# A change to a kernel

A Trainium2 kernel in raw Bass. Each change is traced through the code before it is run; then its result is given, and at the end why.

## The inputs

From the reference program:

~~~python
kernel_name = 'mk_prb_d1_jaxref_r2_8697a6'
~~~

The reference program's inputs, by name, type and shape:

~~~text
L0_attn_x: float32 [4, 1024, 1024]
L0_attn_Wq: float32 [1024, 1024]
L0_attn_bq: float32 [1024]
L0_attn_Wk: float32 [1024, 1024]
L0_attn_bk: float32 [1024]
L0_attn_Wv: float32 [1024, 1024]
L0_attn_bv: float32 [1024]
L0_attn_Wg: float32 [1024, 1024]
L0_attn_bg: float32 [1024]
L0_attn_Wo: float32 [1024, 1024]
L0_attn_bo: float32 [1024]
L0_attn_gn_w: float32 [1024]
L0_attn_gn_b: float32 [1024]
L0_attn_decay: float32 [16]
L0_ffn_weight: float32 [1024, 1024]
L0_ffn_bias: float32 [1024]
L0_ffn_x_tensor_scale: float32 []
~~~

## The kernel

This version passes the check below. Parts that the changes do not touch are left out, as marked.

~~~python
from contextlib import ExitStack
import numpy as np
import concourse.bass as bass
from concourse import mybir
F32 = mybir.dt.float32
F16 = mybir.dt.float16
BF16 = mybir.dt.bfloat16
I32 = mybir.dt.int32
# ... lines 9 to 15 stand in the diff
HEADS = 16
HD = E // HEADS
PAIRS = HEADS // 2
KT = E // P
HK = KT // 2
GROUP = 512
CH = GROUP // P
GROUPS = BATCH * SEQ // GROUP
VW = HD + 1
SUB = 64
# ... lines 26 to 33 left out
MATS = ("k", "v", "q", "g")
SLICES = 2 * len(MATS)
BATCHES = PAIRS // 2 + 1
# ... lines 37 to 41 left out
START, FIRST, SECOND, MIDDLE, TAIL = range(5)
BODIES = (0, CH, CH, CH * (GROUPS - 2), CH)
PER = {
# ... lines 45 to 50 left out
    "attn_full": (1, 2, 2, 2, 0), "gstats": (0, 2, 2, 2, 0), "within": (0, 2, 2, 2, 0), "normed": (1, 2, 2, 2, 0),
    "gated": (1, 2, 2, 2, 0), "y_ready": (1, 2, 2, 2, 0),
    "xn_ready": (4, 1, 1, 1, 0), "xq_ready": (1, 1, 1, 1, 0),
    "xhi_ready": (8, 1, 1, 1, 0), "xlo_ready": (1, 1, 1, 1, 0), "xT_full": (8, 0, 0, 0, 0), "xnT_ready": (8, 0, 0, 0, 0),
    "f_max": (1, 2, 0, 0, 0),
    "res_biased": (0, 0, 1, 1, 1), "out_ready": (0, 0, 1, 1, 1), "late_full": (0, 0, 0, 0, 2), "late_added": (0, 0, 0, 0, 2), "late_ready": (1, 0, 0, 0, 1),
    "xqf_ready": (0, 0, 2, 0, 0), "xqf_moved": (1, 0, 2, 0, 0), "f_loaded": (0, 2, 2, 0, 0),
    "xq_moved": (1, 1, 1, 1, 0), "x_moved": (1, 2, 2, 2, 0),
# ... lines 59 to 65 stand in the diff
PRIMED_ACT = ("mm0_free", "mm1_free", "t0_free", "t1_free", "normed")
PRIMED_DVE = ("probs_ready", "xq_ready", "f_max", "late_ready")
PRIMED_POOL = ("gated", "y_ready", "xlo_ready")
PRIMED_SP = ("out_stored", "late_stored", "xq_moved", "xqf_moved", "x_moved")
PRIMED = PRIMED_PE + PRIMED_ACT + PRIMED_DVE + PRIMED_POOL + PRIMED_SP
def at(name, phase, body, k):
    unit = 16 if name in DMA else 1
    if phase == START:
        return ((name in PRIMED) + k) * unit
    base = PER[name][START] + sum(PER[name][f] * BODIES[f] for f in range(FIRST, phase))
    return body * (PER[name][phase] * unit) + (base + k) * unit
# ... lines 77 to 82 left out
def run_phase(eng, phase, body):
# ... lines 84 to 90 left out
    else:
        group = {SECOND: 1, TAIL: GROUPS}[phase]
        with eng.Fori(0, BODIES[phase]) as i:
            body(phase, i, group % 2, i, group)
def build(nc, a):
    with ExitStack() as ctx:
        def sb(name, shape, dt=F32):
            return ctx.enter_context(nc.sbuf_tensor(name, shape, dt))
        def bank(name):
            return ctx.enter_context(nc.psum_tensor(name, [P, GROUP], F32))
        xnT = sb("xnT", [P, 2, 2, KT, GROUP], F16)
        yT = sb("yT", [P, 2, 2, PAIRS, GROUP], F16)
        wo = sb("wo", [P, 2, KT, E], F16)
        wf = sb("wf", [P, KT, E], BF16)
        wring = sb("wring", [P, 4, 2, KT, P], F16)
# ... lines 106 to 111 stand in the diff
        lam = sb("lam", [P, PAIRS])
        out_bias = sb("out_bias", [P, E])
        cols = sb("cols", [P, 7])
        maxs = sb("maxs", [P, 53])
        alls = sb("alls", [P, 53])
        found = sb("found", [P, BATCHES, 2, 7])
        back = sb("back", [P, BATCHES, 2, 7])
        up = sb("up", [P, BATCHES, 2, 7])
        down = sb("down", [P, 4, PAIRS])
        kq_down = sb("kq_down", [P, 2])
        o_found = sb("o_found", [P, 3, KT])
        carry = sb("carry", [P, PAIRS, VW])
# ... lines 124 to 128 left out
        gate = sb("gate", [P, 2, GROUP])
# ... lines 130 to 137 left out
        xt = sb("xt", [P, E])
# ... lines 139 to 147 left out
        EXTRA, FMAX = SLICES * BATCHES, SLICES * BATCHES + 5
        col = lambda i: cols[:, i:i + 1]
        extra_max = lambda i: alls[:, EXTRA + i:EXTRA + i + 1]
        x_r6, w_ts, w_r6, ffn_scale, out_scale, y_gain, y_least = (col(i) for i in range(7))
        const = {name: consts[:, first:first + n] for name, (first, n) in CONSTS.items()}
        ident, ages, causal, pos, dec_h, dec_c, left, x_ts = (const[name] for name in (
# ... lines 154 to 157 left out
        mm = [bank("mm0"), bank("mm1")]
        tp = [bank("tp0"), bank("tp1")]
        banks = {"mm0": mm[0], "mm1": mm[1], "t0": tp[0], "t1": tp[1]}
        four = ctx.enter_context(nc.psum_tensor("four", [P, 4, GROUP], F32))
        sc = [four[:, 0], four[:, 1]]
        ao = [four[:, 2], four[:, 3]]
        s = {name: ctx.enter_context(nc.semaphore(name)) for name in PER}
        const_in = ctx.enter_context(nc.semaphore("const_in"))
        bias_in = ctx.enter_context(nc.semaphore("bias_in"))
        raw_in = [ctx.enter_context(nc.semaphore(f"raw_in{c}")) for c in range(SLICES)]
        stored = [ctx.enter_context(nc.semaphore(f"stored{c}")) for c in range(SLICES)]
        bounded = ctx.enter_context(nc.semaphore("bounded"))
        summed = ctx.enter_context(nc.semaphore("summed"))
# ... lines 171 to 177 stand in the diff
        lo_done = ctx.enter_context(nc.semaphore("lo_done"))
        masked = ctx.enter_context(nc.semaphore("masked"))
        ages_scaled = ctx.enter_context(nc.semaphore("ages_scaled"))
        tables = ctx.enter_context(nc.semaphore("tables"))
        x_in = [ctx.enter_context(nc.semaphore(f"x_in{j}")) for j in range(CH)]
        bias_sum = ctx.enter_context(nc.semaphore("bias_sum"))
        pe_turn = ctx.enter_context(nc.semaphore("pe_turn"))
        v_ones = ctx.enter_context(nc.semaphore("v_ones"))
        raw = wf[:].rearrange("p a b -> p (a b)").bitcast(F32), yT[:, 1].rearrange("p a b c -> p (a b c)").bitcast(F32)
        raw = [raw[c // 4][:, c % 4 * E:(c % 4 + 1) * E] for c in range(SLICES)]
        def halves(b, c):
# ... lines 189 to 194 stand in the diff
        late_res = probs[:].rearrange("p a b c -> p (a b c)")
        def increment(bk, k):
            c = k // 2
            if k % 2 == 0:
                return tp[bk][:, c * VW:(c + 1) * VW]
            first = CH * SUB + c % 2 * VW
            return sc[c // 2][:, first:first + VW]
        block = ctx.enter_context(nc.Block())
        def waiter(eng, phase, body):
            return lambda name, k: eng.wait_ge(s[name], at(name, phase, body, k))
        @block.sync
        def _(sp):
            for name in PRIMED_SP:
                sp.sem_inc(s[name], 16)
            def load_raw(b, c):
                if b:
                    sp.wait_ge(lo_done, SLICES * (b - 1) + c + 1)
                src = a["w_o"][c * P:(c + 1) * P, :] if b == BATCHES - 1 else a["w_" + MATS[c % 4]][2 * b + c // 4]
                sp.dma_start(raw[c], src).then_inc(raw_in[c], 16)
            def store_parts(b, c):
                sp.wait_ge(lo_done, SLICES * b + c + 1)
                for r in (0, PAIRS) if b == 0 and c < 4 else (2 * b + c // 4,):
                    sp.dma_start(a["parts"][c % 4, r].rearrange("p (b x) -> p b x", b=2), halves(b, c))\
                      .then_inc(stored[c], 16)
# ... lines 219 to 228 left out
            def body(phase, i, parity, q, group):
                w = waiter(sp, phase, i)
                rows = ds(group * GROUP - GROUP + q * P, P) if phase != FIRST else None
                def load_x(ahead):
                    first = group * GROUP + GROUP + q * P + ahead * P
                    sp.dma_start(xt[:], a["x"][ds(first, P), :]).then_inc(s["x_loaded"], 16)
                def load_f(j):
                    sp.dma_start(ftile[:], a["w_f"][ds(q * (2 * P) + j * P, P), :]).then_inc(s["f_loaded"], 16)
                def load_f_raw(t):
                    if t:
                        sp.wait_ge(s["f_max"], at("f_max", START, 0, t))
# ... lines 240 to 245 left out
                def move_x():
                    sp.dma_start(xqT[:, 1 - parity, ds(q, 1)].rearrange("p a k t -> p (a k) t"), xq[:],
                                 transpose=True).then_inc(s["xq_moved"], 16)
# ... lines 249 to 252 left out
                def load_slice(u, n):
                    w(f"mm{n % 2}_full", mm_use(u, n))
                    if (phase, i, u) == (FIRST, 0, 0):
                        sp.wait_ge(stored[n], 32)
                        sp.wait_ge(lo_done, 4 + n + 1)
                        src, dst = wo[:, :, 4 + n, :], wring[:, n].rearrange("p b k x -> p b (k x)")
                    else:
                        if phase == FIRST:
                            wait_stored(n, q * 2 + u + 1)
                        src = a["parts"][n, ds(q * 2 + u + 1, 1)].rearrange("a p n -> p (a n)")
                        dst = wring[:, n].rearrange("p a b c -> p (a b c)")
                    sp.dma_start(dst, src).then_inc(s["w_" + MATS[n]], 16)
                if phase == TAIL:
# ... lines 266 to 269 left out
                    sp.wait_ge(s["x_loaded"], at("x_loaded", TAIL, 0, 0))
                    sp.dma_start(xt[:], a["out"][ds(q * P, P), :]).then_inc(s["x_loaded"], 16)
                    w("late_ready", 1)
                    sp.dma_start(a["out"][ds(q * P, P), :], xt[:]).then_inc(s["late_stored"], 16)
# ... lines 274 to 276 left out
                if phase == FIRST:
# ... lines 278 to 282 left out
                    def pass_on(slices):
                        for c in slices:
                            if i + 1 < BATCHES - 1:
                                store_parts(i + 1, c)
# ... lines 287 to 308 stand in the diff
                    pass_on(range(4, SLICES))
                    load_slice(1, 2)
                    next_f()
                    load_slice(1, 3)
# ... lines 313 to 315 left out
                if phase == SECOND:
                    w("f_max", 0)
                    load_f(0)
                    load_slice(0, 0)
                    load_slice(0, 1)
                    move_x_parts()
                    load_slice(0, 2)
# ... lines 323 to 336 left out
                for n in range(4):
                    load_slice(0, n)
# ... lines 339 to 341 left out
                for n in range(4):
                    load_slice(1, n)
                w("out_ready", 1)
                sp.dma_start(a["out"][rows, :], res[:]).then_inc(s["out_stored"], 16)
                move_x()
# ... lines 347 to 354 stand in the diff
                sp.wait_ge(s[name], at(name, TAIL, CH, 0))
            sp.wait_ge(s["x_loaded"], at("x_loaded", TAIL, CH, 0))
        @block.gpsimd
        def _(pool):
# ... lines 359 to 361 left out
            nc.gpsimd.tensor_tensor(dmask[:], ages.unsqueeze(1).broadcast_to([P, HEADS, SUB]),
                                    dec_h.unsqueeze(2).broadcast_to([P, HEADS, SUB]), ALU.mult)
# ... lines 364 to 371 stand in the diff
            pool.wait_ge(bias_in, 16 * 2)
            nc.gpsimd.tensor_tensor(out_bias[:], out_bias[:], res[:], ALU.add).then_inc(bias_sum, 1)
            def body(phase, i, parity, q, group):
# ... lines 375 to 379 left out
                def decay_q(u):
                    w("kq_split", 2 * u + 2)
                    factor = qfac[:, ds(q * 2 + u, 1), :].broadcast_to([P, CH, P])
# ... lines 383 to 385 left out
                def gate_y(u):
# ... lines 387 to 389 left out
                    hi, lo = (yT[:, parity, j, ds(q * 2 + u, 1), :].rearrange("p a t -> p (a t)") for j in range(2))
                    nc.gpsimd.tensor_tensor(hi, gn[:], gate[:, u], ALU.mult)
                    nc.gpsimd.tensor_tensor(gate[:, u], gn[:], gate[:, u], ALU.mult).then_inc(s["gated"], 1)
                    w("gated", u + 1)
                    nc.gpsimd.tensor_tensor(lo, gate[:, u], hi, ALU.subtract).then_inc(s["y_ready"], 1)
                def x_lo():
                    w("xhi_ready", 1)
                    nc.gpsimd.tensor_tensor(xhl[:, 1], xt[:], xhl[:, 0], ALU.subtract).then_inc(s["xlo_ready"], 1)
# ... lines 398 to 405 left out
                    return
                split(1, kT[:], kparts)
# ... lines 408 to 417 stand in the diff
                split(4, qT[:, 1], qparts)
                decay_q(1)
                gate_y(0)
                if phase == SECOND:
                    add_biases()
                gate_y(1)
            for phase in (FIRST, SECOND, MIDDLE, TAIL):
                run_phase(pool, phase, body)
        @block.scalar
        def _(act):
# ... lines 428 to 440 left out
            def square(b, slices):
                for c in slices:
# ... lines 443 to 448 stand in the diff
            def scale_of(b, c):
                return o_up[:, c:c + 1] if b == BATCHES - 1 else up[:, b, c // 4, c % 4:c % 4 + 1]
            def split_hi(b, slices):
                act.wait_ge(scales, b + 2 if b else slices[0] // 4 + 1)
                for c in slices:
                    nc.scalar.activation(halves(b, c)[:, 0], raw[c], ACT.Copy, scale=scale_of(b, c)).then_inc(hi_done, 1)
            w = waiter(act, START, 0)
            square(0, range(0, 4))
# ... lines 457 to 459 left out
            split_hi(0, range(0, 4))
            square(0, range(4, SLICES))
            split_hi(0, range(4, SLICES))
            def body(phase, i, parity, q, group):
# ... lines 464 to 467 left out
                def evacuate(u, n):
                    use = mm_use(u, n)
                    w(f"mm{n % 2}_full", use)
                    dst = (kT[:], vT[:], qT[:, u], gate[:, u])[n]
                    if n == 3:
                        w("y_ready", 0)
                    if n == 0 and u == 1:
                        w("scores_full", 1)
                    if n % 2 == 0:
                        nc.scalar.activation((kparts, None, qparts)[n][:, 0], mm[0][:], ACT.Identity,
                                             bias=bias[:, n, pair(u)], scale=down[:, n, pair(u)])
                    nc.scalar.activation(dst, mm[n % 2][:], ACT.Silu if n == 3 else ACT.Identity,
                                         bias=bias[:, n, pair(u)], scale=down[:, n, pair(u)])\
                      .then_inc(s[f"mm{n % 2}_free"], 1)
                def x_hi():
                    w("x_moved", 0)
                    w("xn_ready", 1)
                    nc.scalar.activation(xhl[:, 0], xt[:], ACT.Copy).then_inc(s["xhi_ready"], 1)
                def decay_k(u):
                    bk, use = uses[f"k{u}"]
                    w(f"t{bk}_full", use)
                    for h in range(2):
                        last = nc.scalar.activation(
                            kn[:, :, h, :], tp[bk][:].rearrange("p (c h d) -> p c h d", c=CH, h=2)[:, :, h, :],
                            ACT.Copy, scale=kfac[:, ds(q * 4 + 2 * u + h, 1)])
                    last.then_inc(s[f"t{bk}_free"], 1)
                def copy_v(u):
                    bk, use = uses[f"v{u}"]
                    w(f"t{bk}_full", use)
                    nc.scalar.activation(v1[:, :, :, 0:HD], tp[bk][:].rearrange("p (c h d) -> p c h d", c=CH, h=2),
                                         ACT.Copy).then_inc(s[f"t{bk}_free"], 1)
                def normalize(u):
                    w("gstats", u + 1)
                    for c in range(CH):
                        for h in range(2):
                            g = h * CH + c
                            last = nc.scalar.activation(
                                work[:, c * P + h * HD:c * P + (h + 1) * HD], ao[h][:, c * VW:c * VW + HD],
                                ACT.Identity, bias=gs[:, 1, g:g + 1], scale=gs[:, 4, g:g + 1])
                    last.then_inc(s["normed"], 1)
                def affine(u, back=0):
                    bk, use = bank_uses(phase)[f"g{u}"]
                    w(f"t{bk}_full", use - 5 * back)
                    w("gated", u - 2 * back)
                    at_pair = ds(q * 2 + 1 + u - 2 * back, 1)
                    nc.scalar.activation(gn[:], tp[bk][:],
                                         ACT.Identity, bias=gnp[:, 1, at_pair], scale=gnp[:, 0, at_pair])\
                      .then_inc(s[f"t{bk}_free"], 1)
# ... lines 516 to 552 stand in the diff
            body(TAIL, 0, 0, 0, GROUPS)
        @block.vector
        def _(dve):
            for name in PRIMED_DVE:
                dve.sem_inc(s[name], 1)
            here = {"phase": START, "body": 0, "n": 0, "scale_n": 0}
            def then(ins):
                here["n"] += 1
                if here["phase"] is None:
                    ins.then_inc(s["scale_step"], 1)
                    dve.wait_ge(s["scale_step"], here["n"])
                else:
                    ins.then_inc(s["step"], 1)
                    dve.wait_ge(s["step"], at("step", here["phase"], here["body"], here["n"]))
# ... lines 567 to 576 left out
            def layernorm(x):
                for h in range(2):
                    last = V.bn_stats(ls[:, 6 * h:6 * h + 6], x[:, h * GROUP:(h + 1) * GROUP])
                then(last)
                V.memset(ls[:, 17:18], 0.0)
                then(V.bn_aggr(ls[:, 12:14], ls[:, 0:12]))
                then(V.tensor_scalar(ls[:, 14:15], ls[:, 13:14], EPS, None, ALU.add))
                rsqrt(ls[:, 15:16], ls[:, 14:15], ls[:, 16:17])
                V.tensor_scalar(x, x, ls[:, 12:13], ls[:, 15:16], ALU.subtract, ALU.mult)\
                 .then_inc(s["xn_ready"], 1)
            def quantize_scales(tile, ts, r6):
                amax, t, e, b, r = (qs[:, j, :] for j in range(5))
                then(V.tensor_reduce(amax, tile[:].rearrange("p (n b) -> p n b", b=BLK), AX_X, ALU.max,
                                     apply_absolute_value=True))
                then(V.tensor_scalar(t, amax, r6, F8_MAX, ALU.mult, ALU.min))
                then(V.tensor_scalar(e.bitcast(I32), t.bitcast(I32), EXP_BITS, None, ALU.bitwise_and))
                then(V.tensor_scalar(e, e, 2.0 ** -6, 1.5 * 2.0 ** 20, ALU.max, ALU.mult))
                then(V.tensor_tensor(t, t, e, ALU.add))
                then(V.tensor_tensor(b, t, e, ALU.subtract))
                then(V.scalar_tensor_tensor(r, b, 0.0, b, ALU.is_equal, ALU.add))
                then(V.tensor_scalar(r, r, ts, None, ALU.mult))
                then(V.reciprocal(r, r))
            def half(tile, h):
                return tile[:, h * GROUP:(h + 1) * GROUP]
            def quantize_half(tile, h, out=xq, done="xq_ready"):
# ... lines 602 to 609 left out
                last = V.tensor_tensor(blocks(half(out, h)), blocks(xa[:]), b, ALU.mult)
                if h:
                    last.then_inc(s[done], 1)
                else:
                    then(last)
            def x_lo(t, j):
                w("xhi_ready", 2 * t + j + 1)
                parts = (xnT[:, 0, i, j * HK:(j + 1) * HK, t * P:(t + 1) * P] for i in range(2))
                hi, lo = parts
                V.tensor_tensor(lo, x_banks[2 * t + j][:].rearrange("p (k t) -> p k t", k=HK), hi, ALU.subtract)\
                 .then_inc(s["xnT_ready"], 1)
            def in_scales(work_of):
                saved = dict(here)
                here.update(phase=None, n=saved["scale_n"])
                work_of()
                n = here["n"]
                here.update(saved)
                here["scale_n"] = n
            def roots(z, sums, number):
                dve.wait_ge(summed, number)
# ... lines 630 to 677 left out
            def split_lo(b, slices):
                for c in slices:
                    dve.wait_ge(hi_done, SLICES * b + c + 1)
                    scale = o_up[:, c:c + 1] if b == BATCHES - 1 else up[:, b, c // 4, c % 4:c % 4 + 1]
                    part = halves(b, c)
                    V.scalar_tensor_tensor(part[:, 1], raw[c], scale, part[:, 0], ALU.mult, ALU.subtract)\
                     .then_inc(lo_done, 1)
            stats = gst[:].rearrange("p a b -> p (a b)")
            mv = ls[:, 0:2 * CH].rearrange("p (t x) -> p t x", x=2)
            var, y, t4 = (ls[:, 8 + 4 * j:12 + 4 * j] for j in range(3))
            dve.wait_ge(const_in, 16)
# ... lines 689 to 695 stand in the diff
            then(V.tensor_scalar(x_r6, x_ts, F4_MAX, None, ALU.mult))
            then(V.reciprocal(x_r6, x_r6))
            for t in range(CH):
                dve.wait_ge(x_in[t], 16)
                for h in range(2):
                    last = V.bn_stats(stats[:, 12 * t + 6 * h:12 * t + 6 * h + 6], xs[t][:, h * GROUP:(h + 1) * GROUP])
            then(last)
            V.memset(ls[:, 19:20], 0.0)
# ... lines 704 to 716 stand in the diff
            dve.wait_ge(tables, 1)
            then(V.tensor_scalar(kfac[:], kfac[:], HD ** -0.5, None, ALU.mult))
            for t in range(CH):
                for j in range(2):
                    x_lo(t, j)
                if t == 1:
                    dve.wait_ge(masked, 1)
                    in_scales(lambda: slice_scales(0, slice(0, 1), 1))
            split_lo(0, range(0, 4))
            in_scales(lambda: slice_scales(0, slice(1, 2), 2))
# ... lines 727 to 735 stand in the diff
                then(V.reciprocal(w_r6, w_r6))
            def body(phase, i, parity, q, group):
                w = waiter(dve, phase, i)
                enter(phase, i)
                uses = bank_uses(phase)
                if phase == TAIL:
                    w("x_loaded", 1)
                    w("late_full", 2)
                    for h in range(2):
                        V.scalar_tensor_tensor(half(xt, h), sc[h], ffn_scale, half(xt, h), ALU.mult, ALU.add)\
# ... lines 746 to 755 left out
                def mask_scores(u):
                    w("scores_full", u + 1)
                    w("attn_full", u)
                    for h in range(2):
                        factor = dmask[:, ds(q * 4 + 2 * u + h, 1), :].broadcast_to([P, CH, SUB])
                        last = V.tensor_tensor(probs[:, h, :, 0:SUB],
                                               sc[h][:, 0:CH * SUB].rearrange("p (c t) -> p c t", c=CH), factor,
                                               ALU.mult)
                    last.then_inc(s["probs_ready"], 1)
                def states(u):
# ... lines 766 to 778 left out
                def group_norm(u):
# ... lines 780 to 783 left out
                    for h in range(2):
                        for c in range(CH):
                            g = h * CH + c
                            last = V.bn_stats(gst[:, g, :], ao[h][:, c * VW:c * VW + HD])
# ... lines 788 to 801 left out
                def find_f_max():
                    for f in f_tiles:
                        dve.wait_ge(s["f_loaded"], at("f_loaded", START, 0, f + 1))
                        V.tensor_reduce(maxs[:, FMAX + f:FMAX + f + 1], ftile[:], AX_X, ALU.max,
                                        apply_absolute_value=True).then_inc(s["f_max"], 1)
                        break
                def scale_batch():
                    if i + 1 < BATCHES - 1:
                        in_scales(lambda: slice_scales(i + 1, slice(0, 2), i + 3))
                    else:
                        in_scales(lambda: output_scales(i + 3))
                def f_half(h):
                    quantize_half(ftile, h, xqf, "xqf_ready")
                def f_scales(j):
# ... lines 816 to 821 stand in the diff
                quantize_scales(xt, x_ts, x_r6)
                w("xq_moved", 0)
                quantize_half(xt, 0)
# ... lines 825 to 856 stand in the diff
                if phase == SECOND:
                    emit_half(w, 1, "mm1", 5)
                    emit_done(w, "mm1_free", 5)
                    f_half(1)
                if phase == MIDDLE:
# ... lines 862 to 868 stand in the diff
                assert here["n"] == PER["step"][phase], (phase, here["n"])
            def emit_half(w, h, bank, use):
                o = half(res, h)
                if h == 0:
                    w("res_biased", 1)
                w(f"{bank}_full", use)
                V.scalar_tensor_tensor(o, banks[bank][:], out_scale, o, ALU.mult, ALU.add)\
                 .then_inc(s[f"{bank}_free"], 1)
            def emit_linear(w, h, bank, use, after="mm0", after_use=None):
# ... lines 878 to 881 left out
                 .then_inc(s[f"{bank}_free"], 1)
            def emit_done(w, name, use):
# ... lines 884 to 890 stand in the diff
        def _(pe):
            for name in PRIMED_PE:
                pe.sem_inc(s[name], 1)
            MM = nc.tensor.matmul
            def sum_slices(b, first, count):
                pe.wait_ge(bounded, SLICES * b + first + count)
                at_batch = slice(SLICES * b + first, SLICES * b + first + count)
                MM(slice_sums[:, first:first + count], ones[:], maxs[:, at_batch], start=True, stop=True)\
# ... lines 899 to 904 stand in the diff
                    for k in range(HK):
                        last = nc.tensor.transpose(x_banks[2 * t + j][:, k * P:(k + 1) * P],
                                                   xs[t][:, (j * HK + k) * P:(j * HK + k + 1) * P], ident)
                    last.then_inc(s["xT_full"], 1)
            pe.wait_ge(ones_set, 1)
            pe.wait_ge(s["xnT_ready"], 1)
            sum_slices(0, 0, 4)
            pe.wait_ge(sums_read, 1)
            sum_slices(0, 4, 4)
            def finish_half(w, parity, q, h, bank, use):
# ... lines 915 to 918 left out
                for k in range(KT):
                    for yj, wj in ((0, 0), (0, 1), (1, 0)):
                        last = MM(out[:], y[:, yj, k, ds(q * P, P)],
                                  wo[:, wj, k, h * GROUP:(h + 1) * GROUP], start=(n == 0), stop=(n == 3 * KT - 1))
                        n += 1
                last.then_inc(s[f"{bank}_full"], 1)
            def linear(out, parity, q, h):
                xs = xqT[:, 1 - parity, ds(q, 1)].rearrange("p a k t -> p (a k) t")
                for k in range(KT):
                    last = MM(out, xs[:, k, :], wf[:, k, h * GROUP:(h + 1) * GROUP],
                              start=(k == 0), stop=(k == KT - 1))
                return last
            def finish_linear(w, parity, q, h, bank, use):
                w(f"{bank}_free", use - 1)
                pe.wait_ge(s["xqf_moved"], at("xqf_moved", MIDDLE, 0, 0))
                linear(banks[bank][:], parity, q, h).then_inc(s[f"{bank}_full"], 1)
            def body(phase, i, parity, q, group, last_g=True):
# ... lines 936 to 939 left out
                def transpose_g(u, back=0):
# ... lines 941 to 943 left out
                    for c in range(CH):
                        last = nc.tensor.transpose(tp[bk][:, c * P:(c + 1) * P], work[:, c * P:(c + 1) * P], ident)
                    last.then_inc(s[f"t{bk}_full"], 1)
                if phase == TAIL:
                    pe.wait_ge(s["xq_moved"], i * 16 + at("xq_moved", TAIL, 0, 1 - CH))
# ... lines 949 to 955 left out
                    pe.wait_ge(s["y_ready"], at("y_ready", TAIL, 0, 0))
# ... lines 957 to 959 left out
                def project(u, n):
# ... lines 961 to 967 left out
                    for k in range(KT):
                        for wj, xj in ((0, 0), (0, 1), (1, 0)):
                            last = MM(mm[n % 2][:], wring[:, n, wj, k, :], xnT[:, parity, xj, k, :],
                                      start=(j == 0), stop=(j == 3 * KT - 1))
                            j += 1
                    last.then_inc(s[f"mm{n % 2}_full"], 1)
                def transpose_kv(u, which, src, evacuated):
# ... lines 975 to 977 left out
                    for c in range(CH):
                        last = nc.tensor.transpose(tp[bk][:, c * P:(c + 1) * P], src[:, c * P:(c + 1) * P], ident)
                    last.then_inc(s[f"t{bk}_full"], 1)
                def scores(u):
                    w("kq_split", 2 * u + 2)
                    w("probs_ready", u)
                    pe.sem_inc(pe_turn, 1)
                    for c in range(CH):
                        for kj, qj in ((0, 0), (0, 1), (1, 0)):
                            for par in range(2):
                                for h in range(2):
                                    r, out = slice(h * HD, (h + 1) * HD), slice(par * SUB, (par + 1) * SUB)
                                    at_t = slice(c * P + par * SUB, c * P + (par + 1) * SUB)
                                    last = MM(sc[h][out, c * SUB:(c + 1) * SUB], kparts[r, kj, at_t],
                                              qparts[r, qj, at_t], start=(kj + qj == 0), stop=(kj == 1))
                    last.then_inc(s["scores_full"], 1)
                def state_increments(u):
# ... lines 995 to 1001 left out
                    for k in range(SUBS):
                        rows, c = slice(k % 2 * SUB, (k % 2 + 1) * SUB), k // 2
                        for h in range(2):
                            last = MM(increment(bk, k)[h * HD:(h + 1) * HD], kn[rows, c, h, :], v1[rows, c, h, :],
                                      start=True, stop=True)
                    last.then_inc(s[f"t{bk}_full"], 1)
                tokens = lambda k: slice(k % 2 * SUB, (k % 2 + 1) * SUB)
                columns = lambda k: slice(k // 2 * VW, (k // 2 + 1) * VW)
                def attend_within(u):
                    w("normed", u)
                    pe.sem_inc(pe_turn, 1)
                    for k in range(SUBS):
                        for h in range(2):
                            last = MM(ao[h][tokens(k), columns(k)], probs[tokens(k), h, k // 2, 0:SUB],
                                      v1[tokens(k), k // 2, h, :], start=(k < 2), stop=False, skip_group_check=True)
                    last.then_inc(s["within"], 1)
                def attend_earlier(u):
# ... lines 1019 to 1023 left out
                    for k in range(1 if parity == 0 else 0, SUBS):
                        for h in range(2):
                            r = slice(h * HD, (h + 1) * HD)
                            last = MM(ao[h][tokens(k), columns(k)], qT[r, u, k * SUB:(k + 1) * SUB], state[r, k],
                                      start=False, stop=True, skip_group_check=True)
                    last.then_inc(s["attn_full"], 1)
                pe.wait_ge(s["xnT_ready"], 2 * CH)
# ... lines 1031 to 1051 stand in the diff
                attend_within(0)
                transpose_kv(1, "k", kT, 0)
                project(1, 2)
                attend_earlier(0)
                transpose_kv(1, "v", vT, 1)
                project(1, 3)
                scores(1)
                if phase == FIRST:
# ... lines 1060 to 1078 left out
            pe.wait_ge(lo_done, SLICES * BATCHES)
# ... lines 1080 to 1083 left out
def kernel(**inputs):
# ... lines 1085 to 1124 left out
    a["parts"] = nc.dram_tensor("parts", (4, PAIRS + 1, P, 2 * KT * P), F16, kind="Internal").ap()
# ... lines 1126 to 1129 left out
~~~

## The check

Each version is built for the chip and then run in the instruction-level simulator with its race detector on. The run must end, and the outputs must be finite and agree with the reference within bounds. A version can fail by a data race, a semaphore race, a deadlock, NaN or inf, wrong values, a read of memory that it has not written, or a refusal by the build. The simulator fills memory that was never written with NaN and refuses most reads of bytes that still belong to an earlier tile. The race detector takes semaphore waits and drains, with what follows from them, as order. Queue order serves between TensorE's matmuls and transposes, except in the row-tile case below; on another engine it does not order a compute instruction's write after an earlier compute instruction's read, whatever the distance. It also counts as data races, when nothing orders them, two engines on one PSUM bank and 32-partition quadrant, reads included; two matmuls from different row tiles of one tiling mode into one bank and quadrant; and two Pool instructions in which different Q7 cores both read or both write the same 16 partitions, the cores being counted from each operand's start partition. A wait on an engine's compute instruction covers its earlier compute instructions. Most reads of SBUF or PSUM bytes last written under another tensor's name are refused, padding included.

## Change 1, to the kernel above

~~~diff
--- before.py
+++ after.py
@@ -9,7 +9,6 @@
 ALU = mybir.AluOpType
 ACT = mybir.ActivationFunctionType
 AX_X = mybir.AxisListType.X
-RMAX = bass.bass_isa.ReduceOp.max
 ds = bass.ds
 P = 128
 BATCH, SEQ, E = 4, 1024, 1024
@@ -59,7 +58,7 @@
     "x_loaded": (1, 1, 1, 1, 1), "res_loaded": (0, 0, 1, 1, 1),
     "out_stored": (1, 0, 1, 1, 1), "late_stored": (1, 0, 0, 0, 1),
     "w_k": (0, 2, 2, 2, 0), "w_v": (0, 2, 2, 2, 0), "w_q": (0, 2, 2, 2, 0), "w_g": (0, 2, 2, 2, 0),
-    "step": (21, 82, 128, 84, 0),
+    "step": (23, 82, 128, 84, 0),
 }
 DMA = {"xq_moved", "xqf_moved", "f_loaded", "x_moved", "x_loaded", "res_loaded", "out_stored", "late_stored", "w_k", "w_v", "w_q", "w_g"}
 PRIMED_PE = ("mm0_full", "mm1_full", "attn_full")
@@ -106,6 +105,7 @@
         xqT = sb("xqT", [P, 2, CH, KT, P], BF16)
         consts = sb("consts", [P, NCONST])
         ones = sb("ones", [P, P])
+        f_row = sb("f_row", [P, P])
         dmask = sb("dmask", [P, HEADS, SUB])
         qfac = sb("qfac", [P, PAIRS, P])
         kfac = sb("kfac", [P, HEADS])
@@ -171,7 +171,9 @@
         sums_read = ctx.enter_context(nc.semaphore("sums_read"))
         ones_set = ctx.enter_context(nc.semaphore("ones_set"))
         row_max = ctx.enter_context(nc.semaphore("row_max"))
-        all_max = ctx.enter_context(nc.semaphore("all_max"))
+        row_turned = ctx.enter_context(nc.semaphore("row_turned"))
+        f_spread = ctx.enter_context(nc.semaphore("f_spread"))
+        f_turned = ctx.enter_context(nc.semaphore("f_turned"))
         scales = ctx.enter_context(nc.semaphore("scales"))
         s["scale_step"] = ctx.enter_context(nc.semaphore("scale_step"))
         hi_done = ctx.enter_context(nc.semaphore("hi_done"))
@@ -189,6 +191,10 @@
             if b == 0 and c < 4:
                 return wring[:, c].rearrange("p b k x -> p b (k x)")
             return wo[:, :, c, :]
+        NEXTRA = FMAX - EXTRA
+        spread = gate[:].rearrange("p a b -> p (a b)")[:, 0:NEXTRA * P]
+        turned = four[:, 0:2].rearrange("p b x -> p (b x)")[:, 0:NEXTRA * P]
+        f_max_turned = ao[0][:, CH * VW:CH * VW + P]
         slice_sums = ao[0][:, GROUP - SLICES:GROUP]
         xs = [xt[:], probs[:].rearrange("p a b c -> p (a b c)"), ftile[:], qT[:].rearrange("p a b -> p (a b)")]
         x_banks = [four[:, 2], four[:, 3], four[:, 0], four[:, 1], tp[0], tp[1], mm[0], mm[1]]
@@ -287,22 +293,26 @@
                             if i + 2 < BATCHES:
                                 load_raw(i + 2, c)
                     for n in range(2):
+                        if i == 0:
+                            load_raw(1, 4 + n)
                         load_slice(0, n)
-                        if i == 0:
-                            store_parts(0, 4 + n)
-                            load_raw(1, 4 + n)
+                    if i == 0:
+                        load_raw(1, 6)
+                        load_raw(1, 7)
                     next_f()
                     load_slice(0, 2)
+                    if i == 0:
+                        for c in range(4, SLICES):
+                            store_parts(0, c)
                     move_x_parts()
+                    load_slice(0, 3)
+                    if i > 0:
+                        pass_on(range(0, 4))
                     w("xq_ready", 1)
                     move_x()
                     load_x(1)
-                    load_slice(0, 3)
                     if i == 0:
-                        for n in (2, 3):
-                            store_parts(0, 4 + n)
-                            load_raw(1, 4 + n)
-                    pass_on(range(0, 4))
+                        pass_on(range(0, 4))
                     load_slice(1, 0)
                     load_slice(1, 1)
                     next_f()
@@ -347,8 +357,8 @@
             sp.wait_ge(s["xT_full"], at("xT_full", START, 0, 2))
             sp.dma_start(xt[:], a["x"][GROUP:GROUP + P, :]).then_inc(s["x_loaded"], 16)
             for c in range(4):
+                load_raw(1, c)
                 store_parts(0, c)
-                load_raw(1, c)
             for phase in (FIRST, SECOND, MIDDLE, TAIL):
                 run_phase(sp, phase, body)
             for name in ("out_stored", "late_stored", "w_k", "w_v", "w_q", "w_g"):
@@ -364,8 +374,6 @@
             nc.gpsimd.tensor_tensor(qfac[:], pos.unsqueeze(1).broadcast_to([P, PAIRS, P]),
                                     dec_c.unsqueeze(2).broadcast_to([P, PAIRS, P]), ALU.mult)\
               .then_inc(ages_scaled, 1)
-            pool.wait_ge(row_max, 1)
-            nc.gpsimd.partition_all_reduce(alls[:, EXTRA:FMAX], maxs[:, EXTRA:FMAX], P, RMAX).then_inc(all_max, 1)
             pool.wait_ge(tables, 1)
             nc.gpsimd.tensor_tensor(dmask[:], dmask[:], causal.unsqueeze(1).broadcast_to([P, HEADS, SUB]),
                                     ALU.mult).then_inc(masked, 1)
@@ -408,10 +416,6 @@
                 split(2, qT[:, 0], qparts)
                 decay_q(0)
                 x_lo()
-                if phase == FIRST and i == CH - 1:
-                    pool.wait_ge(s["f_max"], at("f_max", SECOND, 0, 0))
-                    nc.gpsimd.partition_all_reduce(alls[:, FMAX:FMAX + KT], maxs[:, FMAX:FMAX + KT],
-                                                   P, RMAX).then_inc(all_max, 1)
                 split(3, kT[:], kparts)
                 if phase == MIDDLE:
                     add_biases()
@@ -443,6 +447,8 @@
                     act.wait_ge(raw_in[c], 16 * (b + 1))
                     if b:
                         act.wait_ge(stored[c], 16 * (b if c >= 4 else b + 1))
+                    if b == 1 and c >= 4:
+                        act.wait_ge(s["w_" + MATS[c - 4]], 16)
                     at_slice = SLICES * b + c
                     nc.scalar.activation(halves(b, c)[:, 0].bitcast(BF16), raw[c], ACT.Square,
                                          accum_out=maxs[:, at_slice:at_slice + 1]).then_inc(bounded, 1)
@@ -516,37 +522,65 @@
                 if phase == TAIL:
                     affine(1, 1)
                     return
-                first = phase == FIRST and i == 0
-                later = phase == FIRST and i > 0
-                if later:
-                    square(i + 1, range(0, 4))
+                if phase == FIRST:
+                    first_group(evacuate, affine, x_hi, copy_v, decay_k, normalize, i)
+                    return
                 evacuate(0, 0)
                 evacuate(0, 1)
-                if not first:
-                    affine(1, 1)
+                affine(1, 1)
                 x_hi()
-                if later:
-                    square(i + 1, range(4, SLICES))
                 evacuate(0, 2)
                 copy_v(0)
                 decay_k(0)
-                if later:
-                    split_hi(i + 1, range(0, 4))
                 evacuate(0, 3)
-                if first:
-                    square(1, range(0, SLICES))
                 evacuate(1, 0)
                 evacuate(1, 1)
                 decay_k(1)
-                if first:
-                    split_hi(1, range(0, 4))
-                if phase == FIRST:
-                    split_hi(i + 1, range(4, SLICES))
                 evacuate(1, 2)
                 copy_v(1)
                 normalize(0)
                 evacuate(1, 3)
                 affine(0)
+                normalize(1)
+            def first_group(evacuate, affine, x_hi, copy_v, decay_k, normalize, i):
+                hi = lambda *slices: split_hi(i + 1, slices)
+                if i == 1:
+                    square(2, range(0, SLICES))
+                evacuate(0, 0)
+                evacuate(0, 1)
+                if i:
+                    affine(1, 1)
+                x_hi()
+                if i:
+                    hi(0, 1)
+                evacuate(0, 2)
+                copy_v(0)
+                decay_k(0)
+                if i:
+                    hi(2, 3)
+                else:
+                    square(1, range(0, 4))
+                evacuate(0, 3)
+                if i:
+                    hi(4, 5, 6, 7)
+                else:
+                    square(1, range(4, SLICES))
+                evacuate(1, 0)
+                evacuate(1, 1)
+                decay_k(1)
+                if i == 0:
+                    hi(0, 1, 2, 3)
+                evacuate(1, 2)
+                copy_v(1)
+                if i == 0:
+                    hi(4, 5, 6, 7)
+                elif i + 2 < BATCHES:
+                    square(i + 2, range(0, 4))
+                normalize(0)
+                evacuate(1, 3)
+                affine(0)
+                if 0 < i < BATCHES - 2:
+                    square(i + 2, range(4, SLICES))
                 normalize(1)
             for phase in (FIRST, SECOND, MIDDLE):
                 run_phase(act, phase, body)
@@ -689,7 +723,9 @@
             for j, src in enumerate((gnp[:, 0, :], gnp[:, 1, :], bias[:, 3, :], bias[:, 0, :], bias[:, 2, :])):
                 last = V.tensor_reduce(maxs[:, EXTRA + j:EXTRA + j + 1], src, AX_X, ALU.max,
                                        apply_absolute_value=True)
-            last.then_inc(row_max, 1)
+            then(last)
+            V.tensor_copy(spread.rearrange("p (j x) -> p j x", x=P),
+                          maxs[:, EXTRA:FMAX].unsqueeze(2).broadcast_to([P, NEXTRA, P])).then_inc(row_max, 1)
             V.memset(ones[:], 1.0).then_inc(ones_set, 1)
             V.memset(state[:], 0.0)
             then(V.memset(v1[:], 1.0))
@@ -704,13 +740,14 @@
             for t in range(CH):
                 last = V.bn_aggr(mv[:, t, :], stats[:, 12 * t:12 * t + 12])
             then(last)
+            dve.wait_ge(row_turned, 1)
+            then(V.tensor_reduce(alls[:, EXTRA:FMAX], turned.rearrange("p (j x) -> p j x", x=P), AX_X, ALU.max))
             then(V.tensor_scalar(var, mv[:, :, 1:2].rearrange("p t x -> p (t x)"), EPS, None, ALU.add))
             rsqrt(y, var, t4)
             for t in range(CH):
                 V.tensor_scalar(xs[t], xs[t], mv[:, t, 0:1], y[:, t:t + 1], ALU.subtract, ALU.mult)\
                  .then_inc(s["xn_ready"], 1)
             w = waiter(dve, START, 0)
-            dve.wait_ge(all_max, 1)
             then(V.tensor_scalar(y_gain, extra_max(0), HD ** 0.5, extra_max(1), ALU.mult, ALU.add))
             then(V.tensor_scalar(y_least, extra_max(2), 1.0, y_gain, ALU.add, ALU.mult))
             then(V.tensor_scalar(y_gain, y_gain, E ** 0.5, None, ALU.mult))
@@ -727,9 +764,13 @@
             split_lo(0, range(4, SLICES))
             dve.wait_ge(bias_sum, 1)
             assert here["n"] == PER["step"][START], ("start", here["n"])
+            def spread_f_max():
+                in_scales(lambda: then(V.tensor_reduce(w_ts, maxs[:, FMAX:FMAX + KT], AX_X, ALU.max)))
+                V.tensor_copy(f_row[:], w_ts.broadcast_to([P, P])).then_inc(f_spread, 1)
             def weight_scales():
-                dve.wait_ge(all_max, 2)
-                then(V.tensor_reduce(w_ts, alls[:, FMAX:FMAX + KT], AX_X, ALU.max))
+                dve.wait_ge(f_turned, 1)
+                dve.wait_ge(summed, BATCHES + 1)
+                then(V.tensor_reduce(w_ts, f_max_turned, AX_X, ALU.max))
                 then(V.tensor_scalar(w_ts, w_ts, 1.0 / (F8_MAX * F4_MAX), None, ALU.mult))
                 then(V.tensor_scalar(w_r6, w_ts, F4_MAX, None, ALU.mult))
                 then(V.tensor_tensor(ffn_scale, w_ts, x_ts, ALU.mult))
@@ -816,6 +857,42 @@
                     w("f_loaded", j + 1)
                     quantize_scales(ftile, w_ts, w_r6)
                     w("xqf_moved", j)
+                if phase == FIRST:
+                    if i == CH - 1:
+                        spread_f_max()
+                    w("x_loaded", 0)
+                    layernorm(xt[:])
+                    w("xn_ready", 1)
+                    quantize_scales(xt, x_ts, x_r6)
+                    w("xq_moved", 0)
+                    quantize_half(xt, 0)
+                    if i == CH - 1:
+                        in_scales(weight_scales)
+                    if i:
+                        scale_batch()
+                        split_lo(i + 1, range(0, 6))
+                    mask_scores(0)
+                    if i == 0:
+                        scale_batch()
+                    quantize_half(xt, 1)
+                    if i:
+                        split_lo(i + 1, range(6, SLICES))
+                    states(0)
+                    find_f_max()
+                    if i == 0:
+                        split_lo(1, range(0, 4))
+                    group_norm(0)
+                    find_f_max()
+                    if i == 0:
+                        split_lo(1, range(4, 6))
+                    mask_scores(1)
+                    states(1)
+                    if i == 0:
+                        split_lo(1, range(6, SLICES))
+                    group_norm(1)
+                    find_f_max()
+                    assert here["n"] == PER["step"][phase], (phase, here["n"])
+                    return
                 w("x_loaded", 0)
                 layernorm(xt[:])
                 w("xn_ready", 1)
@@ -825,32 +902,20 @@
                 quantize_half(xt, 1)
                 if phase == SECOND:
                     f_scales(0)
-                if phase == FIRST and i:
-                    scale_batch()
-                    split_lo(i + 1, range(0, 4))
                 mask_scores(0)
                 if phase == SECOND:
                     f_half(0)
-                find_f_max()
-                if phase == FIRST and i:
-                    split_lo(i + 1, range(4, 6))
-                if phase == FIRST and i == 0:
-                    scale_batch()
                 states(0)
                 if phase == SECOND:
                     f_half(1)
-                if phase == FIRST:
-                    split_lo(i + 1, range(6 if i else 0, SLICES))
                 group_norm(0)
-                find_f_max()
                 if phase == SECOND:
                     f_scales(1)
                 mask_scores(1)
                 if phase == SECOND:
                     f_half(0)
                 states(1)
-                if phase != FIRST:
-                    emit_half(w, 0, "mm0", 5)
+                emit_half(w, 0, "mm0", 5)
                 if phase == MIDDLE:
                     emit_linear(w, 0, "mm1", 5)
                 group_norm(1)
@@ -862,7 +927,6 @@
                     emit_half(w, 1, "t1", 4)
                     emit_linear(w, 1, "mm1", 6, "t1", 4)
                     emit_done(w, "mm1_free", 6)
-                find_f_max()
                 if phase == MIDDLE and parity == 0:
                     for _ in range(2):
                         then(V.tensor_copy(ls[:, 17:18], ls[:, 15:16]))
@@ -884,7 +948,6 @@
                 w(name, use)
                 V.tensor_copy(ls[:, 19:20], ls[:, 15:16]).then_inc(s["out_ready"], 1)
             run_phase(dve, FIRST, body)
-            in_scales(weight_scales)
             for phase in (SECOND, MIDDLE, TAIL):
                 run_phase(dve, phase, body)
         @block.tensor
@@ -899,6 +962,10 @@
                     .then_inc(summed, 1)
             pe.wait_ge(const_in, 16)
             w = waiter(pe, START, 0)
+            pe.wait_ge(row_max, 1)
+            for j in range(NEXTRA):
+                last = nc.tensor.transpose(turned[:, j * P:(j + 1) * P], spread[:, j * P:(j + 1) * P], ident)
+            last.then_inc(row_turned, 1)
             for t in range(CH):
                 w("xn_ready", t + 1)
                 for j in range(2):
@@ -1031,21 +1098,24 @@
                 pe.wait_ge(s["x_moved"], group * (CH * 2 * 16) + 16)
                 project(0, 0)
                 project(0, 1)
+                if phase == FIRST and i:
+                    w("normed", 0)
+                    if i == CH - 1:
+                        pe.wait_ge(f_spread, 1)
+                        nc.tensor.transpose(f_max_turned, f_row[:], ident).then_inc(f_turned, 1)
+                    sum_slices(i + 1, 0, SLICES)
                 if last_g:
                     transpose_g(1, 1)
                 project(0, 2)
                 transpose_kv(0, "v", vT, 1)
                 transpose_kv(0, "k", kT, 0)
-                if phase == FIRST and i:
-                    w("normed", 0)
-                    sum_slices(i + 1, 0, SLICES)
                 project(0, 3)
                 project(1, 0)
-                scores(0)
-                project(1, 1)
                 if phase == FIRST and i == 0:
                     pe.wait_ge(sums_read, 2)
                     sum_slices(1, 0, SLICES)
+                scores(0)
+                project(1, 1)
                 state_increments(0)
                 if phase == FIRST:
                     pe.wait_ge(sums_read, i + 3)
~~~

### Trace

**1. The hunks in order.**
- `RMAX` goes. START `step` goes from 21 to 23.
- New SBUF `f_row` [P,P] F32 (512 B). New semaphores `row_turned`, `f_spread`, `f_turned`; `all_max` goes.
- Views: `spread` on `gate`, `turned` on `four[:,0:2]`, `f_max_turned` on `ao[0]` columns 260:388.
- SP: the FIRST order of `load_raw`, `store_parts`, `load_slice`, `pass_on` and `move_x` changes; in START `load_raw(1,c)` precedes its store.
- Pool: both `partition_all_reduce` calls and their waits go.
- ACT: `square(1,c>=4)` also waits on `w_*`; FIRST uses `first_group`.
- DVE: START spreads and reduces; FIRST gets its own body; `weight_scales` moves into FIRST i=3.
- PE: START transposes, an f transpose, and earlier `sum_slices`.

**2. Shapes of the START reduction.** `NEXTRA` = 5, so `spread` takes 640 of the 1024 columns of `gate`. `turned` covers 640 columns: j=0..3 fill bank 0 of `four`, and j=4 takes the first 128 columns of bank 1, so no transpose crosses a bank. Every operand is F32. The transpose of a column broadcast along the free axis gives each partition all 128 values, so the free-axis max is the global max. A single instruction may read several PSUM banks, as the Trainium skill says in "Advanced Engine Details and Errata".

**3. Order in START.** `then(last)` puts a semaphore wait between the `maxs` writes and the copy into `spread`. PE waits `const_in` (for `ident`) and `row_max`. DVE waits `row_turned` and reduces inside `then`. Could the x transposes overwrite `turned` while DVE reads it? `x_banks[2]` and `[3]` are those banks, written at t=1 after `w("xn_ready", 2)`; DVE increments `xn_ready` only after the reduce. `gate` is next written in the printed code by `evacuate(0,3)`, behind `mm1_full`, which PE raises after its reads. Any START use of `gate` in the omitted lines is not visible. Two added `then` calls give 21+2 = 23.

**4. Pool's removed waits.** `row_max` stood before `tables`. The remaining `dmask` multiply needs `tables` and its own earlier product, neither of which came from `row_max`. The f reduction's consumer now waits `f_turned`.

**5. SP and ACT in FIRST i=0: buffers.** `load_slice(0,n)` reads `wo[:, :, 4+n]`, and `square(1,4+n)` writes that slice. Is the write ordered after both DMA readers? `stored[c]` >= 16 covers the store. `act.wait_ge(s["w_" + MATS[c - 4]], 16)` covers the ring load. Can another increment meet that 16? The second `w_k` DMA follows project(1,0), which consumes the first load, so 16 comes from the first DMA alone. Raw slices c>=4 lie in `yT[:,1]`; `load_raw(1,c)` waits `lo_done` c+1, after their last reader.

**6. i=0: cycles.** PE needs `bounded` 16 before scores(0). ACT reaches `square(1,4..7)` after evacuate(0,3) and needs `w_g` 16, which means SP's `load_slice(0,3)`, which needs project(0,3), ahead of the sum on PE. SP first does `move_x_parts`, whose Pool half follows x_hi and evacuate(0,2), both earlier on ACT. The `xq_ready` wait now follows `load_slice(0,3)`. That matters, because DVE raises it only after mask_scores(0) and scale_batch, hence after `bounded` 16. With the old placement a cycle would form; here the load comes first.

Next, DVE's split_lo(1,0..3) waits for ACT's `hi(0,1,2,3)` after decay_k(1). That needs PE's `sums_read` 3 and transpose_kv(1,k), and DVE has passed scale_batch and states(0) by then. `hi(4..7)` precedes normalize(0), while DVE does group_norm(0) before split_lo 4..5. SP's pass_on(4..7) gets `lo_done` 16 after states(1), and no earlier DVE step needs SP beyond `next_f` number two, issued before it.

**7. i=1 (middle).** square(2,0..7) opens ACT's body. It needs `stored` 48 for c<4 (2+1 stores), 32 for c>=4, and `raw_in` 48, all from body 0's pass_on. PE needs `bounded` 24 before transpose_g, and affine(1,1) follows on ACT. DVE's scale_batch waits `summed` 4. split_lo(2,0..5) needs hi up to slice 5, after evacuate(0,3), which does not need mask_scores(0). SP's pass_on(0..3) then gives `raw_in` 64 and `stored` 64 for square(3,0..3). square(3,4..7) precedes normalize(1) and needs pass_on(4..7), which asks for `lo_done` 24, `xq_ready` and an f_max; none needs normalize(1).

**8. i=2 and i=3.** Body 2 squares batch 4 and body 3 squares none, so `bounded` reaches 40. `summed` is 2+4 = 6 = BATCHES+1.

f maxima: three find calls and three `next_f` calls per body give 3+3+2 if the iterator is the eight tiles; its definition is omitted. The eighth would then be the second call of body 2, before further `then` waits, so spread_f_max at i=3 reads completed `maxs` columns. The wait inside `in_scales` orders the `w_ts` write before the `f_row` copy.

**9. The f transpose in `ao[0]`.** PE waits `normed` 0 (ACT has finished with the bank) and `f_spread`. Columns 260:388 are disjoint from the sums at 504:512 and from the attention columns 0:260. `first_mm` clears bits, not data, as the Trainium skill's PSUM page states, so the following sum leaves the transpose readable. Would DVE read the bank while PE writes the sum? `dve.wait_ge(summed, BATCHES + 1)` closes this. PE's next write to `ao[0]` waits `sums_read` 6, and weight_scales precedes scale_batch on DVE. The w_ts rewrite comes many waited steps after the f_row copy read it.

**10. Earlier sums generally.** At i=0 the sum follows `xnT_ready` 8 and `sums_read` 2. At i>=1 `normed` 0 and the previous body's `sums_read` protect the bank. square and split_hi write the same halves, ordered by bounded, summed, scales.

**11. DVE scratch.** scale_batch, and weight_scales at i=3, now run between quantize_half(xt,0) and (xt,1). Those halves keep scales in `qs`. weight_scales as printed does not touch `qs`; the temporaries of slice_scales and output_scales are omitted, so that part stays open. The FIRST step total of 82 keeps the same helpers and is only reordered. SECOND and MIDDLE lose only calls that did nothing there, and `emit_half` runs where `phase != FIRST` held.

**12. Space.** 512 B are added; the total cannot be formed from the printed allocations.

**13. Weighing.** No printed line gives a cycle or an unordered pair. The riskiest new access is DVE's read of `f_max_turned` in a bank that PE writes again, closed by the `summed` wait. Residual risk lies in omitted scratch and START uses of `gate`. The forecast is a pass.

Verdict before the run: it passes the check (chance of passing: 77 in 100).

### Result

The version passed the check. It also gave the right result on a Trainium2 chip.

## Why change 1 passed

A near version failed with a data race:

~~~text
RaceCondition: Single-core race (core 0)
WRITE(wo) without proper synchronization with prior op READ(wo) that updates w_g to 16, but this WRITE only waited on w_g >= 0. The prior op is SDMA packets on HWDGE queue of SP (qSPDynamicHW) engines 0,1,2,3,4,5,6,7,8,9,10,11,12,13,14,15 (#42 on engine 0).
Prior Instruction I-129 :  SP DMACopy wait:S[lo_done]>=8 out=[dt.float16@wring_set+6144:[[8192, 128], [1024, 2], [1, 1024]]] in=[dt.float16@wo_set+7168:[[16384, 128], [8192, 2], [1, 1024]]] queue=qSPDynamicHW mode=Copy oob_is_err=True cce_op=AluOpType.bypass single_packet=False ant_dge_precooked=False  update:S[w_g]+=16
[cut]
~~~

From that version to this one:

~~~diff
--- before.py
+++ after.py
@@ -448,4 +448,6 @@
                     if b:
                         act.wait_ge(stored[c], 16 * (b if c >= 4 else b + 1))
+                    if b == 1 and c >= 4:
+                        act.wait_ge(s["w_" + MATS[c - 4]], 16)
                     at_slice = SLICES * b + c
                     nc.scalar.activation(halves(b, c)[:, 0].bitcast(BF16), raw[c], ACT.Square,
@@ -768,4 +770,5 @@
             def weight_scales():
                 dve.wait_ge(f_turned, 1)
+                dve.wait_ge(summed, BATCHES + 1)
                 then(V.tensor_reduce(w_ts, f_max_turned, AX_X, ALU.max))
                 then(V.tensor_scalar(w_ts, w_ts, 1.0 / (F8_MAX * F4_MAX), None, ALU.mult))
~~~

The place most easily broken is FIRST, `i == 0`. Mechanism, from the code: `load_slice(0, n)` copies `wo[:, :, 4 + n, :]` into `wring`, and `square(1, ...)` then overwrites that same `wo` slice through `halves(1, 4 + n)`. ACT's preceding `evacuate(0, 3)` does not cover the copy. It waits for `mm1_full` of project(0, 3), and SP's `load_slice(0, 3)` waits for that same use before it issues. So the copy may only begin then; it brings the weights of the next pair. For slice 7, `stored[7]` covers only the store, a different DMA, which SP issues before the copy.

The line that orders it is `act.wait_ge(s["w_" + MATS[c - 4]], 16)`. Without it, the near version's I-129 (source `wo_set+7168`, slice 7; `w_g` += 16, behind `lo_done` >= 8) raced with a later write of `wo` that "only waited on w_g >= 0". The cut message does not name the writer; it is likely the Square of `square(1, ...)` at c = 7.

The deciding rule comes from the Trainium skill's DMA page: all data of a DMA has landed only at the full 16. The message applies it to the read of the source.

The wait closes no cycle, because `load_slice(0, 3)` now precedes `w("xq_ready", 1)` on SP.

The trace in hindsight. Step 5 decided it: it asked whether both DMA readers of `wo` slices 4 to 7 were ordered before the Square, named a wait for the store and one for the ring copy, and showed that 16 can come only from the first load. Step 6 adds why the wait does not hang. Its remark that the old placement of `load_slice(0,3)` would form a cycle follows from the code but was not run. Recounted: `bounded` 40, `summed` 6, `stored` 48 and 64, START `step` 23, `ao[0]` columns 260:388. Steps 3, 8, 11 and 12 left doubts on unprinted lines: START uses of `gate`, the list of f tiles, scratch of the scale helpers, and space. The passing run settles these for the checker; the chip run gave the right result.

To carry over. When a write is moved ahead of later work and reuses the source of a DMA copy, check that it waits for that copy's own full count or for something from which that count follows; a wait shared with the copy's issue, or on another DMA that reads the same bytes and is issued before the copy, does not cover it. Then check that the DMA can be issued without the work that the new wait holds back.
